# A change to a kernel

A Trainium2 kernel in raw Bass for eight cores. Each change is traced through the code before it is run; then its result is given, and at the end why.

## The inputs

From the reference program:

~~~python
kernel_name = 'mk_seq_preln_d1_jaxref_2048_523892'
def setup_inputs(seed: int = 0):
    np.random.seed(seed)
    _w = jnp.asarray
    def _L0_attn_setup():
        import jax, jax.numpy as jnp
        import numpy as np
        DIM = 2048
        N_HEAD = 16
        HEAD_DIM = DIM // N_HEAD
        key = jax.random.key(seed)
        k1, k2, k3 = jax.random.split(key, 3)
        B, N = (8, 4096)
        x = jax.random.normal(k1, (B, N, DIM), dtype=jnp.float32)
        w_qkv = jax.random.normal(k2, (3 * DIM, DIM), dtype=jnp.float32) * DIM ** (-0.5)
        w_proj = jax.random.normal(k3, (DIM, DIM), dtype=jnp.float32) * DIM ** (-0.5)
        return {'x': x, 'w_qkv': w_qkv, 'w_proj': w_proj}
    _L0_attn_in = _L0_attn_setup()
    def _L0_ffn_setup():
        import jax, jax.numpy as jnp
        import numpy as np
        LHS_BITS = 8
        RHS_BITS = 8
        def fake_quant(x, bits, axes):
            qmax = 2.0 ** (bits - 1) - 1.0
            amax = jnp.max(jnp.abs(x), axis=axes, keepdims=True)
            scale = jnp.where(amax > 0, amax / qmax, jnp.ones_like(amax))
            q = jnp.clip(jnp.round(x / scale), -qmax, qmax) * scale
            return x + jax.lax.stop_gradient(q - x)
        key = jax.random.key(seed)
        k1, k2, k3 = jax.random.split(key, 3)
        B, S, D, F = (4, 2048, 2048, 2048)
        x = jax.random.normal(k1, (B, S, D), dtype=jnp.float32)
        kernel = jax.random.normal(k2, (D, F), dtype=jnp.float32) * (1.0 / np.sqrt(D))
        bias = jax.random.normal(k3, (F,), dtype=jnp.float32) * 0.02
        return {'x': x, 'kernel': kernel, 'bias': bias}
    _L0_ffn_in = _L0_ffn_setup()
    _d = {
        "L0_attn_x": _L0_attn_in["x"],
        "L0_attn_w_qkv": _L0_attn_in["w_qkv"],
        "L0_attn_w_proj": _L0_attn_in["w_proj"],
        "L0_ffn_kernel": _L0_ffn_in["kernel"],
        "L0_ffn_bias": _L0_ffn_in["bias"],
    }
    _x0 = _d["L0_attn_x"]
    _d["L0_attn_x"] = jax.random.normal(jax.random.fold_in(jax.random.key(seed), 1), (1, 8192, 2048), dtype=_x0.dtype)
    del _x0
    return _d
~~~

## The kernel

This version passes the check below.

~~~python
import numpy as np
import ml_dtypes
import concourse.bass as bass
import concourse.mybir as mybir
from concourse.bass_utils import run_bass_kernel_spmd
BF = ml_dtypes.bfloat16
F32 = mybir.dt.float32
BF16 = mybir.dt.bfloat16
AF = mybir.ActivationFunctionType
ALU = mybir.AluOpType
AX = mybir.AxisListType
NL, D, H, HD, E = 1024, 2048, 16, 128, 6144
NT, NC, NE, NG = 8, 16, 48, 32
SCALE = float(HD) ** -0.5
EPS = 1e-5
GUARD = 1e-30
Q = 1.0 / 127.0
MAGIC = 12582912.0
NW = 6
HEADE = 4
TAILE = NW
PREP0 = 10
JOBS = ([(e, 0) for e in range(HEADE)] + [(e, 1) for e in range(HEADE)]
        + [(e, h) for e in range(HEADE, NE - TAILE) for h in range(2)]
        + [(e, 0) for e in range(NE - TAILE, NE)]
        + [(e, 1) for e in range(NE - TAILE, NE)])
NJ = len(JOBS)
JIDX = {jb: j for j, jb in enumerate(JOBS)}
NQ = NJ - TAILE
P0 = TAILE
Y0 = P0 + 32
NS = Y0 + 32
def _qbank(j):
    if j >= NQ:
        return (j - NQ) % 2
    return j % 5 if j < NQ - 10 else j % 3
QBANK = [_qbank(j) for j in range(NJ)]
QPREV = [max([i for i in range(j) if QBANK[i] == QBANK[j]], default=None)
         for j in range(NJ)]
def build_program():
    nc = bass.Bass("TRN2", target_bir_lowering=False)
    d_xatt = nc.dram_tensor("x_att", [NL, D], F32, kind="ExternalInput").ap()
    d_xres = nc.dram_tensor("x_res", [NL, D], F32, kind="ExternalInput").ap()
    d_wqkv = nc.dram_tensor("wqkv", [128 * NE, D], F32, kind="ExternalInput").ap()
    d_wp = nc.dram_tensor("wp", [512, 8192], F32, kind="ExternalInput").ap()
    d_wkT = nc.dram_tensor("wkT", [D, D], F32, kind="ExternalInput").ap()
    d_bias = nc.dram_tensor("bias", [1, D], F32, kind="ExternalInput").ap()
    d_ident = nc.dram_tensor("ident", [128, 128], BF16, kind="ExternalInput").ap()
    d_neg = nc.dram_tensor("neg", [128, 128], BF16, kind="ExternalInput").ap()
    d_out = nc.dram_tensor("out", [NL, D], F32, kind="ExternalOutput").ap()
    d_kq = nc.dram_tensor("kq_spill", [512, 8192], BF16).ap()
    d_bq = nc.dram_tensor("bq_spill", [1, D], F32).ap()
    BASE = 16640
    def A(name, shape, dt, offset):
        return nc.alloc_sbuf_tensor_at(name, shape, dt, offset=BASE + offset)
    aT = A("aT", [128, 16384], BF16, offset=0)
    qT = A("qT", [128, 16384], BF16, offset=32768)
    kT = A("kT", [128, 16384], BF16, offset=65536)
    vT = A("vT", [128, 16384], BF16, offset=98304)
    wpq = [A(f"wpq{u}", [128, 8192], BF16,
             offset=(131072 + 16384 * u) if u < 3 else 0) for u in range(4)]
    wqb = [A(f"wqb{i}", [128, 2048], BF16, offset=180224 + 4096 * i)
           for i in range(NW)]
    Ebuf = [A(f"Ebuf{i}", [128, 512], BF16, offset=204800 + 1024 * i)
            for i in range(2)]
    aTT = [A(f"aTT{i}", [128, 512], BF16, offset=206848 + 1024 * i)
           for i in range(2)]
    V8 = [A(f"V8{i}", [128, 512], BF16, offset=208896 + 1024 * i)
          for i in range(2)]
    ident = A("ident", [128, 128], BF16, offset=210944)
    neg = A("neg", [128, 128], BF16, offset=211200)
    cols = A("cols", [128, 312], F32, offset=211456)
    xbuf = [A(f"xbuf{t}", [128, 2048], F32,
              offset=(131072 + 8192 * t) if t < 6 else (65536 + 8192 * (t - 6)))
            for t in range(NT)]
    abuf = [A(f"abuf{i}", [128, 2048], BF16, offset=81920 + 4096 * i)
            for i in range(4)]
    wkf = [A(f"wkf{i}", [128, 2048], F32, offset=98304 + 8192 * i)
           for i in range(2)]
    kqr = [A(f"kqr{i}", [128, 2048], BF16, offset=114688 + 4096 * i)
           for i in range(2)]
    kqt = [A(f"kqt{i}", [128, 2048], BF16, offset=122880 + 4096 * i)
           for i in range(2)]
    sT = qT
    xqT = A("xqT", [128, 16384], BF16, offset=32768)
    xr = A("xr", [128, 16384], F32, offset=65536)
    kq = [A(f"kq{u}", [128, 8192], BF16,
            offset=16384 if u == 0 else 131072 + 16384 * (u - 1))
          for u in range(4)]
    zb = [A(f"zb{i}", [128, 2048], F32, offset=180224 + 8192 * i)
          for i in range(2)]
    qx = A("qx", [128, 2048], BF16, offset=196608)
    bqb = A("bqb", [128, 2048], F32, offset=202752)
    tt = [A(f"tt{i}", [128, 2048], F32, offset=8192 * i) for i in range(2)]
    def cc(i, n=1):
        return cols[:, i:i + n]
    C_BN = [0, 24]
    C_BN2 = [48, 72]
    C_MV = [96 + 2 * t for t in range(8)]
    C_RS = [112 + t for t in range(8)]
    C_NB = [120 + t for t in range(8)]
    C_KA = [128 + i for i in range(2)]
    C_KS = [130 + i for i in range(17)]
    C_KR = [147 + i for i in range(17)]
    C_NM = [164, 168]
    C_NBX = [172, 176]
    C_DEN = [180, 184]
    C_RD = [188, 192]
    C_MV2 = [196 + 2 * t for t in range(8)]
    C_NMU = [212 + t for t in range(8)]
    C_RS2 = [220 + t for t in range(8)]
    C_AM = [228 + t for t in range(8)]
    C_SC = [236 + t for t in range(8)]
    C_RR = [244 + t for t in range(8)]
    C_SX = [252 + t for t in range(8)]
    C_YM = [260 + 4 * i for i in range(2)]
    C_SY = [268 + t for t in range(8)]
    C_RY = [276 + t for t in range(8)]
    C_EPS = 284
    pF = [nc.alloc_psum_tensor(f"pF{i}", [128, 512], F32) for i in range(5)]
    pH = [nc.alloc_psum_tensor(f"pH{i}", [128, 1024], BF16) for i in range(3)]
    sems, cnt = {}, {}
    def S_(name):
        if name not in sems:
            sems[name] = nc.semaphore(name).__enter__()
            cnt[name] = 0
        return sems[name]
    def inc(instr, name, k=1):
        h = S_(name)
        instr.then_inc(h, k)
        cnt[name] += k
        return (name, cnt[name])
    def wt(eng, handle):
        eng.wait_ge(S_(handle[0]), handle[1])
    def xr_half(b, h):
        c0 = 8192 * h + 1024 * b
        return xr[:, c0:c0 + 1024]
    def xr_quarter(b, u):
        c0 = 8192 * (u // 2) + 1024 * b + 512 * (u % 2)
        return xr[:, c0:c0 + 512]
    def xr_tile(b):
        return xr.rearrange("p (h b c) -> p b h c", h=2, b=8)[:, b, :, :]
    def halves(tile):
        return tile.rearrange("p (h c) -> p h c", h=2)
    def qkv_dst(e, h):
        T = (qT, kT, vT)[e // 16]
        return T.rearrange("p (x i t) -> p i x t", x=128, i=16, t=8)[
            :, e % 16, 64 * h:64 * h + 64, :]
    def qkv_src(j):
        return pF[QBANK[j]][:, :].rearrange("p (x t) -> p x t", x=64, t=8)
    def at_dst(t, hb):
        return aT.rearrange("p (c n) -> p c n", c=NC)[
            :, 8 * hb:8 * hb + 8, 128 * t:128 * (t + 1)]
    def wait_job_evac(eng, j):
        if j % 2 == 0:
            eng.wait_ge(S_("qEvV"), j // 2 + 1)
        else:
            eng.wait_ge(S_("qEvS"), j // 2 + 1)
    def wait_half_evac(eng, i, semV, semS):
        if i % 2 == 0:
            eng.wait_ge(S_(semV), i // 2 + 1)
        else:
            eng.wait_ge(S_(semS), i // 2 + 1)
    with nc.Block() as blk:
        @blk.sync
        def _(sync):
            inc(sync.dma_start(ident[:, :], d_ident[:, :]), "cL", 16)
            inc(sync.dma_start(neg[:, :], d_neg[:, :]), "cL", 16)
            for t in range(NT):
                inc(sync.dma_start(xbuf[t][:, :],
                                   d_xatt[128 * t:128 * (t + 1), :]),
                    f"xL{t}", 16)
            sync.wait_ge(S_("qMM"), 3)
            inc(sync.dma_start(wkf[1][:, :], d_bias.partition_broadcast(128)),
                "bL", 16)
            inc(sync.dma_start(wkf[0][:, :], d_wkT[0:128, :]), "kL0", 16)
            sync.wait_ge(S_("bQ"), 1)
            inc(sync.dma_start(d_bq[:, :], wkf[1][0:1, :]), "bSt", 16)
            sync.wait_ge(S_("bSt"), 16)
            inc(sync.dma_start(wkf[1][:, :], d_wkT[128:256, :]), "kL1", 16)
            for ft in range(NC):
                if ft + 2 < NC:
                    sync.wait_ge(S_("kQ"), ft + 1)
                    inc(sync.dma_start(
                        wkf[ft % 2][:, :],
                        d_wkT[128 * (ft + 2):128 * (ft + 3), :]),
                        f"kL{ft % 2}", 16)
                sync.wait_ge(S_("kEvV"), ft + 1)
                sync.wait_ge(S_("kEvS"), ft + 1)
                u, f4 = ft // 4, ft % 4
                inc(sync.dma_start(
                    d_kq[128 * u:128 * (u + 1), 2048 * f4:2048 * (f4 + 1)],
                    kqt[ft % 2][:, :]), f"kSt{ft % 2}", 16)
            sync.wait_ge(S_("kSt0"), 128)
            sync.wait_ge(S_("kSt1"), 128)
            sync.wait_ge(S_("qMM"), NJ)
            for b in range(NT):
                sync.wait_ge(S_("tS"), 4 * b + 4)
                sync.wait_ge(S_("tV"), 4 * b + 4)
                inc(sync.dma_start(
                    xr_tile(b), d_xres[128 * b:128 * (b + 1), :].rearrange(
                        "p (h c) -> p h c", h=2)), f"xrL{b}", 16)
                if b == 1:
                    inc(sync.dma_start(kq[0][:, :], d_kq[0:128, :]), "kqL0", 16)
            sync.wait_ge(S_("tO"), NG)
            inc(sync.dma_start(bqb[:, :], d_bq.partition_broadcast(128)),
                "bqL", 16)
            for u in range(1, 4):
                sync.wait_ge(S_("pMM"), 28 + u)
                inc(sync.dma_start(kq[u][:, :], d_kq[128 * u:128 * (u + 1), :]),
                    f"kqL{u}", 16)
            for k in range(NT - 1):
                sync.wait_ge(S_("yR"), k + 1)
                inc(sync.dma_start(
                    d_out[128 * k:128 * (k + 1), :].rearrange(
                        "p (h c) -> p h c", h=2), xr_tile(k)), "oS", 16)
            k = NT - 1
            for h in range(2):
                sync.wait_ge(S_("yRh"), h + 1)
                inc(sync.dma_start(
                    d_out[128 * k:128 * (k + 1), 1024 * h:1024 * (h + 1)],
                    xr_half(k, h)), "oS", 16)
            sync.wait_ge(S_("oS"), 16 * (NT + 1))
        @blk.gpsimd
        def _(g):
            def wq_load(e):
                inc(g.dma_start(wqb[e % NW][:, :],
                                d_wqkv[128 * e:128 * (e + 1), :]),
                    f"wL{e % NW}", 16)
            def wp_load(u, i):
                inc(g.dma_start(wpq[u][:, 2048 * i:2048 * (i + 1)],
                                d_wp[128 * u:128 * (u + 1),
                                     2048 * i:2048 * (i + 1)]),
                    f"wpL{u}", 16)
            for e in range(NE):
                if e == 0:
                    g.wait_ge(S_("xL2"), 16)
                elif e == 1:
                    g.wait_ge(S_("xL3"), 16)
                if e >= NW:
                    g.wait_ge(S_("qMM"), JIDX[(e - NW, 1)] + 1)
                wq_load(e)
                if e >= 12 and e % 2 == 0 and (e - 12) // 2 < 12:
                    n = (e - 12) // 2
                    wp_load(n // 4, n % 4)
            g.wait_ge(S_("qMM"), NJ)
            for i in range(4):
                wp_load(3, i)
        @blk.scalar
        def _(s):
            def norm(t):
                s.wait_ge(S_("aVar"), t + 1)
                h = inc(s.activation(cc(C_RS[t]), cc(C_MV[t] + 1), AF.Ln,
                                     bias=cc(C_EPS)), "sS")
                wt(s, h)
                h = inc(s.activation(cc(C_RS[t]), cc(C_RS[t]), AF.Exp,
                                     scale=-0.5), "sS")
                wt(s, h)
                s.wait_ge(S_("aMu"), t + 1)
                h = inc(s.mul(cc(C_NB[t]), cc(C_NB[t]), cc(C_RS[t])), "sS")
                wt(s, h)
                if t >= 4:
                    s.wait_ge(S_("aT"), 2 * (t - 3))
                inc(s.activation(abuf[t % 4][:, :], xbuf[t][:, :], AF.Identity,
                                 bias=cc(C_NB[t]), scale=cc(C_RS[t])), "aN")
            def at_evac(t):
                s.wait_ge(S_("aT"), 2 * t + 2)
                src = pH[(2 * t + 1) % 3][:, :].rearrange("p (c n) -> p c n", c=8)
                inc(s.copy(at_dst(t, 1), src), "aEvS")
            def q_evac(j):
                e, h = JOBS[j]
                s.wait_ge(S_("qMM"), j + 1)
                if e == 32:
                    s.wait_ge(S_("kSt0"), 128)
                    s.wait_ge(S_("kSt1"), 128)
                inc(s.copy(qkv_dst(e, h), qkv_src(j)), "qEvS")
            def k_round(ft):
                s.wait_ge(S_("kSc"), ft + 1)
                inc(s.activation(wkf[ft % 2][:, :], wkf[ft % 2][:, :], AF.Copy,
                                 bias=MAGIC, scale=cc(C_KR[ft])), "kZ")
            def k_evac(ft):
                i = 16 + 2 * ft + 1
                s.wait_ge(S_("kT"), 2 * ft + 2)
                if ft >= 2:
                    s.wait_ge(S_(f"kSt{ft % 2}"), 16 * (ft // 2))
                inc(s.copy(kqt[ft % 2][:, 1024:2048], pH[i % 3][:, :]), "kEvS")
            def exps(g):
                s.wait_ge(S_("vMx"), g + 1)
                if g >= 2:
                    s.wait_ge(S_("tA"), g - 1)
                for j in range(4):
                    cs = slice(128 * j, 128 * (j + 1))
                    i = s.activation(Ebuf[g % 2][:, cs], pF[3 + g % 2][:, cs],
                                     AF.Exp, bias=cc(C_NBX[g % 2] + j),
                                     scale=SCALE,
                                     accum_out=cc(C_DEN[g % 2] + j))
                inc(i, "sEx")
            def att_evac(g):
                s.wait_ge(S_("tA"), g + 1)
                if g >= 2:
                    s.wait_ge(S_("tO"), g - 1)
                inc(s.copy(aTT[g % 2][:, :], pH[g % 2][:, 512:1024]), "sAT")
            def st_evac(g):
                s.wait_ge(S_("tO"), g + 1)
                inc(s.copy(sT[:, 512 * g:512 * (g + 1)], pF[2][:, :]), "sSt")
            def l_center(b):
                s.wait_ge(S_("lMu"), b + 1)
                if b >= 2:
                    s.wait_ge(S_("lQ"), b - 1)
                inc(s.activation(halves(zb[b % 2]), xr_tile(b), AF.Identity,
                                 bias=cc(C_NMU[b])), "lC")
                h = inc(s.activation(cc(C_RS2[b]), cc(C_MV2[b] + 1), AF.Ln,
                                     bias=cc(C_EPS)), "sS")
                wt(s, h)
                inc(s.activation(cc(C_RS2[b]), cc(C_RS2[b]), AF.Exp,
                                 scale=-0.5), "lRs")
            def l_round(b):
                s.wait_ge(S_("lR"), b + 1)
                inc(s.activation(zb[b % 2][:, :], zb[b % 2][:, :], AF.Copy,
                                 bias=MAGIC, scale=cc(C_RR[b])), "lZ")
            def l_evac(b, hb):
                s.wait_ge(S_("lT"), 2 * b + hb + 1)
                c0 = 2048 * b + 1024 * hb
                inc(s.copy(xqT[:, c0:c0 + 1024], pH[2][:, :]), "lEv")
            def y_round(k):
                s.wait_ge(S_("yS"), k + 1)
                inc(s.activation(tt[k % 2][:, :], tt[k % 2][:, :], AF.Copy,
                                 bias=MAGIC, scale=cc(C_RY[k])), "yZ")
            s.wait_ge(S_("aVar0"), 1)
            for t in range(NT):
                norm(t)
                if t >= 1:
                    at_evac(t - 1)
            at_evac(NT - 1)
            for j in range(NQ):
                if j % 2 == 1:
                    q_evac(j)
                ft, ph = (j - PREP0) // 3, (j - PREP0) % 3
                if ph == 1 and 0 <= ft < NC:
                    k_round(ft)
                if ph == 1 and 0 <= ft - 1 < NC:
                    k_evac(ft - 1)
            for sl in range(NS + 2):
                if sl >= 2 and sl - 2 < NG:
                    st_evac(sl - 2)
                if 1 <= sl <= TAILE and (NQ + sl - 1) % 2 == 1:
                    q_evac(NQ + sl - 1)
                if sl < NG:
                    exps(sl)
                if 1 <= sl and sl - 1 < NG:
                    att_evac(sl - 1)
                r = sl - P0 - 5
                if r >= 0 and r % 4 == 0 and r // 4 < NT:
                    l_center(r // 4)
                if r >= 1 and (r - 1) % 4 == 0 and (r - 1) // 4 < NT:
                    l_round((r - 1) // 4)
                if r >= 3 and (r - 3) % 4 == 0 and (r - 3) // 4 < NT:
                    l_evac((r - 3) // 4, 0)
                if r >= 4 and (r - 4) % 4 == 0 and (r - 4) // 4 < NT:
                    l_evac((r - 4) // 4, 1)
                r = sl - Y0 - 5
                if r >= 0 and r % 4 == 0 and r // 4 < NT - 1:
                    y_round(r // 4)
            k = NT - 1
            s.wait_ge(S_("yS"), NT)
            for h in range(2):
                cs = slice(1024 * h, 1024 * (h + 1))
                inc(s.activation(tt[k % 2][:, cs], tt[k % 2][:, cs], AF.Copy,
                                 bias=MAGIC, scale=cc(C_RY[k])), "yZ")
        @blk.vector
        def _(v):
            def stats(t):
                v.wait_ge(S_(f"xL{t}"), 16)
                c0 = C_BN[t % 2]
                for q4 in range(4):
                    h = inc(v.bn_stats(cc(c0 + 6 * q4, 6),
                                       xbuf[t][:, 512 * q4:512 * (q4 + 1)]),
                            "vS")
                wt(v, h)
                h = inc(v.bn_aggr(cc(C_MV[t], 2), cc(c0, 24)), "aVar")
                wt(v, h)
                inc(v.tensor_scalar(cc(C_NB[t]), cc(C_MV[t]), -1.0, None,
                                    ALU.mult), "aMu")
            def at_evac(t):
                v.wait_ge(S_("aT"), 2 * t + 1)
                src = pH[(2 * t) % 3][:, :].rearrange("p (c n) -> p c n", c=8)
                inc(v.tensor_copy(at_dst(t, 0), src), "aEvV")
            def q_evac(j):
                e, h = JOBS[j]
                v.wait_ge(S_("qMM"), j + 1)
                if e == 32:
                    v.wait_ge(S_("kSt0"), 128)
                    v.wait_ge(S_("kSt1"), 128)
                inc(v.tensor_copy(qkv_dst(e, h), qkv_src(j)), "qEvV")
            def scale_of(amax, sc, rc, name):
                h = inc(v.tensor_scalar(sc, amax, Q, GUARD, ALU.mult, ALU.max),
                        "vS")
                wt(v, h)
                return inc(v.reciprocal(rc, sc), name)
            def bias_quant():
                v.wait_ge(S_("bL"), 16)
                h = inc(v.reduce_max(cc(C_KA[1]), wkf[1][:, :], AX.X,
                                     apply_absolute_value=True), "vS")
                wt(v, h)
                h = scale_of(cc(C_KA[1]), cc(C_KS[16]), cc(C_KR[16]), "vS")
                wt(v, h)
                h = inc(v.tensor_scalar(wkf[1][:, :], wkf[1][:, :],
                                        cc(C_KR[16]), MAGIC, ALU.mult, ALU.add),
                        "vS")
                wt(v, h)
                inc(v.tensor_scalar(wkf[1][:, :], wkf[1][:, :], MAGIC,
                                    cc(C_KS[16]), ALU.subtract, ALU.mult), "bQ")
            def k_scale(ft):
                v.wait_ge(S_(f"kL{ft % 2}"), 16 * (ft // 2 + 1))
                h = inc(v.reduce_max(cc(C_KA[ft % 2]), wkf[ft % 2][:, :], AX.X,
                                     apply_absolute_value=True), "vS")
                wt(v, h)
                scale_of(cc(C_KA[ft % 2]), cc(C_KS[ft]), cc(C_KR[ft]), "kSc")
            def k_quant(ft):
                v.wait_ge(S_("kZ"), ft + 1)
                if ft >= 2:
                    v.wait_ge(S_("kT"), 2 * ft - 2)
                inc(v.tensor_scalar(kqr[ft % 2][:, :], wkf[ft % 2][:, :], MAGIC,
                                    cc(C_KS[ft]), ALU.subtract, ALU.mult), "kQ")
            def k_evac(ft):
                i = 16 + 2 * ft
                v.wait_ge(S_("kT"), 2 * ft + 1)
                if ft >= 2:
                    v.wait_ge(S_(f"kSt{ft % 2}"), 16 * (ft // 2))
                inc(v.tensor_copy(kqt[ft % 2][:, 0:1024], pH[i % 3][:, :]),
                    "kEvV")
            def row_max(g):
                v.wait_ge(S_("tS"), g + 1)
                h = inc(v.tensor_reduce(
                    cc(C_NM[g % 2], 4),
                    pF[3 + g % 2].rearrange("p (j n) -> p j n", j=4), AX.X,
                    ALU.max, negate=True), "vS")
                wt(v, h)
                inc(v.tensor_scalar(cc(C_NBX[g % 2], 4), cc(C_NM[g % 2], 4),
                                    SCALE, None, ALU.mult), "vMx")
            def v8_evac(g):
                v.wait_ge(S_("tV"), g + 1)
                if g >= 2:
                    v.wait_ge(S_("tO"), g - 1)
                inc(v.tensor_copy(V8[g % 2][:, :], pH[g % 2][:, 0:512]), "vV8")
            def a_norm(g):
                v.wait_ge(S_("sEx"), g + 1)
                h = inc(v.reciprocal(cc(C_RD[g % 2], 4), cc(C_DEN[g % 2], 4)),
                        "vS")
                wt(v, h)
                e3 = Ebuf[g % 2].rearrange("p (j n) -> p j n", j=4)
                rb = cc(C_RD[g % 2], 4).unsqueeze(2).broadcast_to([128, 4, 128])
                inc(v.tensor_tensor(e3, e3, rb, ALU.mult), "vNm")
            def p_evac(b, u):
                v.wait_ge(S_("pMM"), 4 * b + u + 1)
                if u == 0:
                    v.wait_ge(S_(f"xrL{b}"), 16)
                xq4 = xr_quarter(b, u)
                h = inc(v.tensor_tensor(xq4, pF[(P0 + 4 * b + u) % 2][:, :], xq4,
                                        ALU.add), "pEv")
                wt(v, h)
                return inc(v.bn_stats(cc(C_BN2[b % 2] + 6 * u, 6), xq4), "vS")
            def l_mean(b, h):
                wt(v, h)
                h = inc(v.bn_aggr(cc(C_MV2[b], 2), cc(C_BN2[b % 2], 24)), "vS")
                wt(v, h)
                inc(v.tensor_scalar(cc(C_NMU[b]), cc(C_MV2[b]), -1.0, None,
                                    ALU.mult), "lMu")
            def l_scale(b):
                v.wait_ge(S_("lC"), b + 1)
                h = inc(v.reduce_max(cc(C_AM[b]), zb[b % 2][:, :], AX.X,
                                     apply_absolute_value=True), "vS")
                wt(v, h)
                scale_of(cc(C_AM[b]), cc(C_SC[b]), cc(C_RR[b]), "lR")
                v.wait_ge(S_("lRs"), b + 1)
                inc(v.tensor_tensor(cc(C_SX[b]), cc(C_SC[b]), cc(C_RS2[b]),
                                    ALU.mult), "lSx")
            def l_quant(b):
                v.wait_ge(S_("lZ"), b + 1)
                if b >= 1:
                    v.wait_ge(S_("lT"), 2 * b)
                inc(v.tensor_scalar(qx[:, :], zb[b % 2][:, :], MAGIC, None,
                                    ALU.subtract), "lQ")
            def y_evac(k, u):
                v.wait_ge(S_("yMM"), 4 * k + u + 1)
                if u == 0:
                    v.wait_ge(S_("lSx"), k + 1)
                if k == 0 and u == 0:
                    v.wait_ge(S_("bqL"), 16)
                cs = slice(512 * u, 512 * (u + 1))
                return inc(v.scalar_tensor_tensor(
                    tt[k % 2][:, cs], pF[(4 * k + u) % 4][:, :], cc(C_SX[k]),
                    bqb[:, cs], ALU.mult, ALU.add), "yEv")
            def y_scale(k, h):
                wt(v, h)
                h = inc(v.reduce_max(cc(C_YM[k % 2]), tt[k % 2][:, :], AX.X),
                        "vS")
                wt(v, h)
                scale_of(cc(C_YM[k % 2]), cc(C_SY[k]), cc(C_RY[k]), "yS")
            def y_clamp(k):
                v.wait_ge(S_("yZ"), k + 1)
                return inc(v.tensor_scalar(tt[k % 2][:, :], tt[k % 2][:, :],
                                           MAGIC, MAGIC, ALU.max, ALU.subtract),
                           "vS")
            def y_add(k, h):
                wt(v, h)
                inc(v.scalar_tensor_tensor(xr_tile(k), halves(tt[k % 2]),
                                           cc(C_SY[k]), xr_tile(k), ALU.mult,
                                           ALU.add), "yR")
            inc(v.memset(cc(C_EPS), EPS), "aVar0")
            stats(0)
            for t in range(1, NT):
                stats(t)
                at_evac(t - 1)
            at_evac(NT - 1)
            for j in range(NQ):
                if j % 2 == 0:
                    q_evac(j)
                if j == PREP0 - 4:
                    bias_quant()
                ft, ph = (j - PREP0) // 3, (j - PREP0) % 3
                if ph == 0 and 0 <= ft < NC:
                    k_scale(ft)
                if ph == 0 and 0 <= ft - 1 < NC:
                    k_evac(ft - 1)
                if ph == 2 and 0 <= ft < NC:
                    k_quant(ft)
            h_bn, h_cl = None, None
            for sl in range(NS + 1):
                if sl < NG:
                    row_max(sl)
                f = sl - 1
                if 0 <= f < TAILE and (NQ + f) % 2 == 0:
                    q_evac(NQ + f)
                if P0 <= f < Y0:
                    b, u = (f - P0) // 4, (f - P0) % 4
                    h_bn = p_evac(b, u)
                    if u == 3:
                        l_mean(b, h_bn)
                if Y0 <= f:
                    k, u = (f - Y0) // 4, (f - Y0) % 4
                    h_ev = y_evac(k, u)
                    if u == 3 and k < NT - 1:
                        y_scale(k, h_ev)
                    if k == NT - 1 and u >= 1:
                        if u == 1:
                            wt(v, h_ev)
                            h_y0 = inc(v.reduce_max(
                                cc(C_YM[k % 2] + 1), tt[k % 2][:, 0:1024], AX.X),
                                "vS")
                        if u == 2:
                            wt(v, h_ev)
                            h_y1 = inc(v.reduce_max(
                                cc(C_YM[k % 2] + 2), tt[k % 2][:, 1024:1536],
                                AX.X), "vS")
                if sl < NG:
                    v8_evac(sl)
                    a_norm(sl)
                r = sl - P0 - 5
                if r >= 0 and r % 4 == 0 and r // 4 < NT:
                    l_scale(r // 4)
                if r >= 2 and (r - 2) % 4 == 0 and (r - 2) // 4 < NT:
                    l_quant((r - 2) // 4)
                r = sl - Y0 - 6
                if r >= 0 and r % 4 == 0 and r // 4 < NT - 1:
                    h_cl = y_clamp(r // 4)
                if r >= 1 and (r - 1) % 4 == 0 and (r - 1) // 4 < NT - 1:
                    y_add((r - 1) // 4, h_cl)
            k = NT - 1
            wt(v, h_ev)
            h_y2 = inc(v.reduce_max(cc(C_YM[k % 2] + 3), tt[k % 2][:, 1536:2048],
                                    AX.X), "vS")
            wt(v, h_y2)
            h = inc(v.reduce_max(cc(C_YM[k % 2]), cc(C_YM[k % 2] + 1, 3), AX.X),
                    "vS")
            wt(v, h)
            scale_of(cc(C_YM[k % 2]), cc(C_SY[k]), cc(C_RY[k]), "yS")
            for h2 in range(2):
                cs = slice(1024 * h2, 1024 * (h2 + 1))
                v.wait_ge(S_("yZ"), k + 1 + h2)
                h = inc(v.tensor_scalar(tt[k % 2][:, cs], tt[k % 2][:, cs],
                                        MAGIC, MAGIC, ALU.max, ALU.subtract),
                        "vS")
                wt(v, h)
                inc(v.scalar_tensor_tensor(xr_half(k, h2), tt[k % 2][:, cs],
                                           cc(C_SY[k]), xr_half(k, h2), ALU.mult,
                                           ALU.add), "yRh")
        @blk.tensor
        def _(tn):
            def a_transpose(t):
                tn.wait_ge(S_("aN"), t + 1)
                for hb in range(2):
                    i = 2 * t + hb
                    if i >= 3:
                        wait_half_evac(tn, i - 3, "aEvV", "aEvS")
                    for j in range(8):
                        c = 8 * hb + j
                        tr = tn.transpose(pH[i % 3][:, 128 * j:128 * (j + 1)],
                                          abuf[t % 4][:, 128 * c:128 * (c + 1)],
                                          ident[:, :])
                    inc(tr, "aT")
            def q_part(j, c0, c1):
                e, h = JOBS[j]
                if c0 == 0:
                    if h == 0:
                        tn.wait_ge(S_(f"wL{e % NW}"), 16 * (e // NW + 1))
                    if QPREV[j] is not None:
                        wait_job_evac(tn, QPREV[j])
                for c in range(c0, c1):
                    mm = tn.matmul(pF[QBANK[j]][:, :],
                                   wqb[e % NW][:, 128 * c:128 * (c + 1)],
                                   aT[:, 1024 * c + 512 * h:
                                      1024 * c + 512 * (h + 1)],
                                   start=(c == 0), stop=(c == NC - 1))
                if c1 == NC:
                    inc(mm, "qMM")
            def k_transpose(ft):
                tn.wait_ge(S_("kQ"), ft + 1)
                for hb in range(2):
                    i = 16 + 2 * ft + hb
                    if i - 3 < 16:
                        wait_half_evac(tn, i - 3, "aEvV", "aEvS")
                    else:
                        wait_half_evac(tn, i - 19, "kEvV", "kEvS")
                    for j in range(8):
                        c = 8 * hb + j
                        tr = tn.transpose(pH[i % 3][:, 128 * j:128 * (j + 1)],
                                          kqr[ft % 2][:, 128 * c:128 * (c + 1)],
                                          ident[:, :])
                    inc(tr, "kT")
            def scores(g):
                if g == 0:
                    tn.wait_ge(S_("qEvV"), NQ // 2)
                    tn.wait_ge(S_("qEvS"), NQ // 2)
                if g == 16:
                    tn.wait_ge(S_("qEvV"), NJ // 2)
                    tn.wait_ge(S_("qEvS"), NJ // 2)
                if g >= 2:
                    tn.wait_ge(S_("sEx"), g - 1)
                for j in range(4):
                    out = pF[3 + g % 2][:, 128 * j:128 * (j + 1)]
                    c0 = 512 * g + 128 * j
                    tn.matmul(out, ident[:, :], neg[:, :], start=True, stop=False)
                    mm = tn.matmul(out, qT[:, c0:c0 + 128], kT[:, c0:c0 + 128],
                                   start=False, stop=True)
                inc(mm, "tS")
            def v_transpose(g):
                if g == 0:
                    tn.wait_ge(S_("kEvV"), NC)
                    tn.wait_ge(S_("kEvS"), NC)
                if g >= 2:
                    tn.wait_ge(S_("vV8"), g - 1)
                for j in range(4):
                    c0 = 512 * g + 128 * j
                    tr = tn.transpose(pH[g % 2][:, 128 * j:128 * (j + 1)],
                                      vT[:, c0:c0 + 128], ident[:, :])
                inc(tr, "tV")
            def a_transp(g):
                tn.wait_ge(S_("vNm"), g + 1)
                if g >= 2:
                    tn.wait_ge(S_("sAT"), g - 1)
                for j in range(4):
                    tr = tn.transpose(pH[g % 2][:, 512 + 128 * j:640 + 128 * j],
                                      Ebuf[g % 2][:, 128 * j:128 * (j + 1)],
                                      ident[:, :])
                inc(tr, "tA")
            def av(g):
                tn.wait_ge(S_("sAT"), g + 1)
                tn.wait_ge(S_("vV8"), g + 1)
                if g >= 1:
                    tn.wait_ge(S_("sSt"), g)
                for j in range(4):
                    cs = slice(128 * j, 128 * (j + 1))
                    mm = tn.matmul(pF[2][:, cs], V8[g % 2][:, cs],
                                   aTT[g % 2][:, cs], start=True, stop=True)
                inc(mm, "tO")
            def p_part(b, u, c0, c1):
                f = P0 + 4 * b + u
                if c0 == 0:
                    if u == 0:
                        tn.wait_ge(S_("sSt"), 4 * b + 4)
                    if b == 0:
                        tn.wait_ge(S_(f"wpL{u}"), 64)
                    if f - 2 < P0:
                        wait_job_evac(tn, NQ + f - 2)
                    else:
                        tn.wait_ge(S_("pEv"), f - 2 - P0 + 1)
                for m in range(c0, c1):
                    mm = tn.matmul(pF[f % 2][:, :],
                                   sT[:, 2048 * b + 128 * m:
                                      2048 * b + 128 * (m + 1)],
                                   wpq[u][:, 512 * m:512 * (m + 1)],
                                   start=(m == 0), stop=(m == NC - 1))
                if c1 == NC:
                    inc(mm, "pMM")
            def l_transpose(b, hb):
                if hb == 0:
                    tn.wait_ge(S_("lQ"), b + 1)
                if b + hb > 0:
                    tn.wait_ge(S_("lEv"), 2 * b + hb)
                for j in range(8):
                    c = 8 * hb + j
                    tr = tn.transpose(pH[2][:, 128 * j:128 * (j + 1)],
                                      qx[:, 128 * c:128 * (c + 1)], ident[:, :])
                inc(tr, "lT")
            def y_part(k, u, c0, c1):
                y = 4 * k + u
                if c0 == 0:
                    if u == 0:
                        tn.wait_ge(S_("lEv"), 2 * k + 2)
                    if k == 0:
                        tn.wait_ge(S_(f"kqL{u}"), 16)
                    if y == 0:
                        tn.wait_ge(S_("pEv"), 32)
                        tn.wait_ge(S_("sSt"), NG)
                        tn.wait_ge(S_("sEx"), NG)
                    if y >= 4:
                        tn.wait_ge(S_("yEv"), y - 3)
                w = kq[u].rearrange("p (f c n) -> p c f n", f=4, c=NC, n=128)
                for c in range(c0, c1):
                    mm = tn.matmul(pF[y % 4][:, :],
                                   xqT[:, 2048 * k + 128 * c:
                                       2048 * k + 128 * (c + 1)],
                                   w[:, c, :, :],
                                   start=(c == 0), stop=(c == NC - 1))
                if c1 == NC:
                    inc(mm, "yMM")
            tn.wait_ge(S_("cL"), 32)
            for t in range(4):
                a_transpose(t)
            tn.wait_ge(S_("aEvV"), 4)
            tn.wait_ge(S_("aEvS"), 4)
            for j in range(NQ):
                if j == HEADE:
                    tn.wait_ge(S_("aEvV"), NT)
                    tn.wait_ge(S_("aEvS"), NT)
                q_part(j, 0, NC)
                if j < HEADE:
                    a_transpose(4 + j)
                ft, ph = (j - PREP0) // 3, (j - PREP0) % 3
                if ph == 0 and 0 <= ft - 1 < NC:
                    k_transpose(ft - 1)
            for sl in range(NS):
                if sl < NG:
                    scores(sl)
                for half in range(2):
                    c0, c1 = 8 * half, 8 * half + 8
                    if sl < P0:
                        q_part(NQ + sl, c0, c1)
                    elif sl < Y0:
                        p_part((sl - P0) // 4, (sl - P0) % 4, c0, c1)
                    else:
                        y_part((sl - Y0) // 4, (sl - Y0) % 4, c0, c1)
                    if half == 0 and sl < NG:
                        v_transpose(sl)
                    if half == 0 and 1 <= sl <= NG:
                        a_transp(sl - 1)
                    if half == 1 and 1 <= sl <= NG:
                        av(sl - 1)
                    r = sl - P0 - 7
                    if half == 1 and r >= 0 and r % 4 == 0 and r // 4 < NT:
                        l_transpose(r // 4, 0)
                    if (half == 1 and r >= 1 and (r - 1) % 4 == 0
                            and (r - 1) // 4 < NT):
                        l_transpose((r - 1) // 4, 1)
    return nc
_CACHE = {}
def _host_inputs(L0_attn_x, L0_attn_w_qkv, L0_attn_w_proj, L0_ffn_kernel,
                 L0_ffn_bias):
    x = np.ascontiguousarray(np.asarray(L0_attn_x, dtype=np.float32)[0])
    Wqkv = np.asarray(L0_attn_w_qkv, dtype=np.float32)
    Wqkv = np.ascontiguousarray(
        Wqkv.reshape(NE, 128, NC, 128).transpose(0, 3, 2, 1)).reshape(128 * NE, D)
    Wp = np.asarray(L0_attn_w_proj, dtype=np.float32).reshape(4, 512, NC, 128)
    Wp = np.ascontiguousarray(Wp.transpose(0, 3, 2, 1)).reshape(512, 8192)
    WkT = np.ascontiguousarray(np.asarray(L0_ffn_kernel, dtype=np.float32).T)
    biasr = np.ascontiguousarray(
        np.asarray(L0_ffn_bias, dtype=np.float32).reshape(1, D))
    ident = np.eye(128, dtype=np.float32).astype(BF)
    m = np.full((128, 128), -1e30, dtype=np.float32)
    for t in range(8):
        m[t::8, t::8] = 0.0
    neg = m.astype(BF)
    a8 = np.arange(8)
    a16 = np.arange(16)
    toks = (128 * a8[:, None, None] + a16[None, :, None]
            + 16 * a8[None, None, :]).reshape(-1)
    in_maps, rows_all = [], []
    for k in range(8):
        rows = (a16[None, :, None] * 512 + 64 * k + 8 * a8[:, None, None]
                + a8[None, None, :]).reshape(-1)
        rows_all.append(rows)
        in_maps.append({
            "x_att": np.ascontiguousarray(x[1024 * k + toks]),
            "x_res": np.ascontiguousarray(x[rows]),
            "wqkv": Wqkv, "wp": Wp, "wkT": WkT, "bias": biasr,
            "ident": ident, "neg": neg,
        })
    return in_maps, rows_all
def kernel(L0_attn_x, L0_attn_w_qkv, L0_attn_w_proj, L0_ffn_kernel, L0_ffn_bias):
    in_maps, rows_all = _host_inputs(L0_attn_x, L0_attn_w_qkv, L0_attn_w_proj,
                                     L0_ffn_kernel, L0_ffn_bias)
    if "p" not in _CACHE:
        _CACHE["p"] = build_program()
    res = run_bass_kernel_spmd(_CACHE["p"], in_maps, core_ids=list(range(8)))
    out = np.empty((1, 8192, 2048), dtype=np.float32)
    for k in range(8):
        out[0, rows_all[k]] = res.results[k]["out"]
    return out
~~~

## The check

Each version is built for the chip and then run in the instruction-level simulator with its race detector on. The run must end, and the outputs must be finite and agree with the reference within bounds. A version can fail by a data race, a semaphore race, a deadlock, NaN or inf, wrong values, a read of memory that it has not written, or a refusal by the build. The simulator fills memory that was never written with NaN and refuses most reads of bytes that still belong to an earlier tile.

## Change 1, to the kernel above

~~~diff
--- before.py
+++ after.py
@@ -117,6 +117,7 @@
     C_SY = [268 + t for t in range(8)]
     C_RY = [276 + t for t in range(8)]
     C_EPS = 284
+    C_NMG = 286
     pF = [nc.alloc_psum_tensor(f"pF{i}", [128, 512], F32) for i in range(5)]
     pH = [nc.alloc_psum_tensor(f"pH{i}", [128, 1024], BF16) for i in range(3)]
     sems, cnt = {}, {}
@@ -132,9 +133,6 @@
         return (name, cnt[name])
     def wt(eng, handle):
         eng.wait_ge(S_(handle[0]), handle[1])
-    def xr_half(b, h):
-        c0 = 8192 * h + 1024 * b
-        return xr[:, c0:c0 + 1024]
     def xr_quarter(b, u):
         c0 = 8192 * (u // 2) + 1024 * b + 512 * (u % 2)
         return xr[:, c0:c0 + 512]
@@ -149,8 +147,9 @@
     def qkv_src(j):
         return pF[QBANK[j]][:, :].rearrange("p (x t) -> p x t", x=64, t=8)
     def at_dst(t, hb):
-        return aT.rearrange("p (c n) -> p c n", c=NC)[
-            :, 8 * hb:8 * hb + 8, 128 * t:128 * (t + 1)]
+        n0 = 128 * (t % 4)
+        return aT.rearrange("p (h c n) -> p h c n", h=2, c=NC)[
+            :, t // 4, 8 * hb:8 * hb + 8, n0:n0 + 128]
     def wait_job_evac(eng, j):
         if j % 2 == 0:
             eng.wait_ge(S_("qEvV"), j // 2 + 1)
@@ -193,14 +192,14 @@
                     kqt[ft % 2][:, :]), f"kSt{ft % 2}", 16)
             sync.wait_ge(S_("kSt0"), 128)
             sync.wait_ge(S_("kSt1"), 128)
-            sync.wait_ge(S_("qMM"), NJ)
             for b in range(NT):
                 sync.wait_ge(S_("tS"), 4 * b + 4)
                 sync.wait_ge(S_("tV"), 4 * b + 4)
                 inc(sync.dma_start(
                     xr_tile(b), d_xres[128 * b:128 * (b + 1), :].rearrange(
                         "p (h c) -> p h c", h=2)), f"xrL{b}", 16)
-                if b == 1:
+                if b == 2:
+                    sync.wait_ge(S_("qMM"), NJ)
                     inc(sync.dma_start(kq[0][:, :], d_kq[0:128, :]), "kqL0", 16)
             sync.wait_ge(S_("tO"), NG)
             inc(sync.dma_start(bqb[:, :], d_bq.partition_broadcast(128)),
@@ -215,12 +214,12 @@
                     d_out[128 * k:128 * (k + 1), :].rearrange(
                         "p (h c) -> p h c", h=2), xr_tile(k)), "oS", 16)
             k = NT - 1
-            for h in range(2):
-                sync.wait_ge(S_("yRh"), h + 1)
+            for i, u in enumerate((3, 2, 0, 1)):
+                sync.wait_ge(S_("yRq"), i + 1)
                 inc(sync.dma_start(
-                    d_out[128 * k:128 * (k + 1), 1024 * h:1024 * (h + 1)],
-                    xr_half(k, h)), "oS", 16)
-            sync.wait_ge(S_("oS"), 16 * (NT + 1))
+                    d_out[128 * k:128 * (k + 1), 512 * u:512 * (u + 1)],
+                    xr_quarter(k, u)), "oS", 16)
+            sync.wait_ge(S_("oS"), 16 * (NT + 3))
         @blk.gpsimd
         def _(g):
             def wq_load(e):
@@ -240,10 +239,9 @@
                 if e >= NW:
                     g.wait_ge(S_("qMM"), JIDX[(e - NW, 1)] + 1)
                 wq_load(e)
-                if e >= 12 and e % 2 == 0 and (e - 12) // 2 < 12:
-                    n = (e - 12) // 2
-                    wp_load(n // 4, n % 4)
-            g.wait_ge(S_("qMM"), NJ)
+                if 33 <= e < 45:
+                    wp_load((e - 33) // 4, (e - 33) % 4)
+            g.wait_ge(S_("qMM"), NQ)
             for i in range(4):
                 wp_load(3, i)
         @blk.scalar
@@ -327,6 +325,7 @@
                 inc(s.activation(tt[k % 2][:, :], tt[k % 2][:, :], AF.Copy,
                                  bias=MAGIC, scale=cc(C_RY[k])), "yZ")
             s.wait_ge(S_("aVar0"), 1)
+            inc(s.activation(cc(C_EPS + 1), cc(C_EPS), AF.Ln), "sS")
             for t in range(NT):
                 norm(t)
                 if t >= 1:
@@ -341,8 +340,8 @@
                 if ph == 1 and 0 <= ft - 1 < NC:
                     k_evac(ft - 1)
             for sl in range(NS + 2):
-                if sl >= 2 and sl - 2 < NG:
-                    st_evac(sl - 2)
+                if sl >= 3 and sl - 3 < NG:
+                    st_evac(sl - 3)
                 if 1 <= sl <= TAILE and (NQ + sl - 1) % 2 == 1:
                     q_evac(NQ + sl - 1)
                 if sl < NG:
@@ -362,11 +361,15 @@
                 if r >= 0 and r % 4 == 0 and r // 4 < NT - 1:
                     y_round(r // 4)
             k = NT - 1
+            s.wait_ge(S_("vNmg"), 1)
             s.wait_ge(S_("yS"), NT)
-            for h in range(2):
-                cs = slice(1024 * h, 1024 * (h + 1))
-                inc(s.activation(tt[k % 2][:, cs], tt[k % 2][:, cs], AF.Copy,
-                                 bias=MAGIC, scale=cc(C_RY[k])), "yZ")
+            for u in range(2):
+                cs = slice(512 * u, 512 * (u + 1))
+                h = inc(s.activation(tt[k % 2][:, cs], tt[k % 2][:, cs], AF.Copy,
+                                     bias=MAGIC, scale=cc(C_RY[k])), "sS")
+                wt(s, h)
+                inc(s.activation(tt[k % 2][:, cs], tt[k % 2][:, cs], AF.Relu,
+                                 bias=cc(C_NMG)), "yQ")
         @blk.vector
         def _(v):
             def stats(t):
@@ -508,6 +511,7 @@
                                            cc(C_SY[k]), xr_tile(k), ALU.mult,
                                            ALU.add), "yR")
             inc(v.memset(cc(C_EPS), EPS), "aVar0")
+            inc(v.memset(cc(C_NMG), -MAGIC), "vNmg")
             stats(0)
             for t in range(1, NT):
                 stats(t)
@@ -553,8 +557,9 @@
                             h_y1 = inc(v.reduce_max(
                                 cc(C_YM[k % 2] + 2), tt[k % 2][:, 1024:1536],
                                 AX.X), "vS")
+                if 1 <= sl <= NG:
+                    v8_evac(sl - 1)
                 if sl < NG:
-                    v8_evac(sl)
                     a_norm(sl)
                 r = sl - P0 - 5
                 if r >= 0 and r % 4 == 0 and r // 4 < NT:
@@ -575,16 +580,21 @@
                     "vS")
             wt(v, h)
             scale_of(cc(C_YM[k % 2]), cc(C_SY[k]), cc(C_RY[k]), "yS")
-            for h2 in range(2):
-                cs = slice(1024 * h2, 1024 * (h2 + 1))
-                v.wait_ge(S_("yZ"), k + 1 + h2)
-                h = inc(v.tensor_scalar(tt[k % 2][:, cs], tt[k % 2][:, cs],
-                                        MAGIC, MAGIC, ALU.max, ALU.subtract),
-                        "vS")
-                wt(v, h)
-                inc(v.scalar_tensor_tensor(xr_half(k, h2), tt[k % 2][:, cs],
-                                           cc(C_SY[k]), xr_half(k, h2), ALU.mult,
-                                           ALU.add), "yRh")
+            for u in (3, 2, 0, 1):
+                cs = slice(512 * u, 512 * (u + 1))
+                tu = tt[k % 2][:, cs]
+                if u >= 2:
+                    h = inc(v.tensor_scalar(tu, tu, cc(C_RY[k]), MAGIC, ALU.mult,
+                                            ALU.add), "vS")
+                    wt(v, h)
+                    h = inc(v.tensor_scalar(tu, tu, MAGIC, MAGIC, ALU.max,
+                                            ALU.subtract), "vS")
+                    wt(v, h)
+                else:
+                    v.wait_ge(S_("yQ"), u + 1)
+                xq4 = xr_quarter(k, u)
+                inc(v.scalar_tensor_tensor(xq4, tu, cc(C_SY[k]), xq4, ALU.mult,
+                                           ALU.add), "yRq")
         @blk.tensor
         def _(tn):
             def a_transpose(t):
@@ -609,8 +619,8 @@
                 for c in range(c0, c1):
                     mm = tn.matmul(pF[QBANK[j]][:, :],
                                    wqb[e % NW][:, 128 * c:128 * (c + 1)],
-                                   aT[:, 1024 * c + 512 * h:
-                                      1024 * c + 512 * (h + 1)],
+                                   aT[:, 8192 * h + 512 * c:
+                                      8192 * h + 512 * (c + 1)],
                                    start=(c == 0), stop=(c == NC - 1))
                 if c1 == NC:
                     inc(mm, "qMM")
@@ -678,7 +688,7 @@
                 f = P0 + 4 * b + u
                 if c0 == 0:
                     if u == 0:
-                        tn.wait_ge(S_("sSt"), 4 * b + 4)
+                        tn.wait_ge(S_("sSt"), 4 * b + 3)
                     if b == 0:
                         tn.wait_ge(S_(f"wpL{u}"), 64)
                     if f - 2 < P0:
@@ -686,6 +696,8 @@
                     else:
                         tn.wait_ge(S_("pEv"), f - 2 - P0 + 1)
                 for m in range(c0, c1):
+                    if u == 0 and m == 12:
+                        tn.wait_ge(S_("sSt"), 4 * b + 4)
                     mm = tn.matmul(pF[f % 2][:, :],
                                    sT[:, 2048 * b + 128 * m:
                                       2048 * b + 128 * (m + 1)],
@@ -751,12 +763,11 @@
                         p_part((sl - P0) // 4, (sl - P0) % 4, c0, c1)
                     else:
                         y_part((sl - Y0) // 4, (sl - Y0) % 4, c0, c1)
-                    if half == 0 and sl < NG:
-                        v_transpose(sl)
                     if half == 0 and 1 <= sl <= NG:
+                        v_transpose(sl - 1)
                         a_transp(sl - 1)
-                    if half == 1 and 1 <= sl <= NG:
-                        av(sl - 1)
+                    if half == 1 and 2 <= sl <= NG + 1:
+                        av(sl - 2)
                     r = sl - P0 - 7
                     if half == 1 and r >= 0 and r % 4 == 0 and r // 4 < NT:
                         l_transpose(r // 4, 0)
~~~

### Trace

1. Hunks in order.
   - `C_NMG = 286` takes a new column of `cols`, and `xr_half` is removed.
   - `at_dst` and the `q_part` operand re-lay `aT` as [half, c, 512].
   - sync: `qMM >= NJ` moves from before the `xr` loads to before the `kq[0]` load at b == 2. The last output leaves in quarters on `yRq`, and the final `oS` wait becomes 16*(NT+3).
   - gpsimd: `wpq[0..2]` loads move to e = 33..44. `wpq[3]` waits `qMM >= NQ`.
   - scalar: a warm-up Ln writes column 285. `st_evac` moves one slot later. The tail does Copy then Relu on quarters 0 and 1, with `yQ`.
   - vector: a memset writes column 286 (`vNmg`). `v8_evac` moves one slot later. The tail handles quarters 3, 2, 0, 1.
   - tensor: `sSt` waits of `p_part` are split. `v_transpose(sl - 1)` now sits directly before `a_transp(sl - 1)`. `av` moves to `av(sl - 2)`.

2. Columns and removed names. `cols` has 312 columns, so 285 and 286 fit and no other constant uses them (C_RY ends at 283, C_EPS is 284). `xr_half` was used only in the two tail pieces, and both were replaced by `xr_quarter`. For u = 0..3 that gives element offsets 0, 512, 8192, 8704 plus 1024b, matching output columns 512u. No stale name is left.

3. `aT` layout. 16384 elements = 2 x 16 x 512. Tile t writes half t//4, columns 128*(t%4); t = 0 goes to half 0 column 0, t = 7 to half 1 column 384. `q_part` reads `8192 * h + 512 * c`, width 512. Writer and reader agree, and the first jobs (h = 0) need only tiles 0..3, covered by `aEvV >= 4` and `aEvS >= 4`.

4. Is `wpq[3]` loaded over live `aT`? It covers bytes 0..16383, exactly half 0. NJ = 4+4+76+6+6 = 96 and NQ = 90. Jobs 90..95 are all `(e, 1)`, reading bytes 16384..32767. `g.wait_ge(S_("qMM"), NQ)` therefore covers every half-0 reader. `kq[0]` at 16384 still waits `qMM >= NJ`. Closed.

5. `wpq[0..2]` at e = 33..44: (e-33)//4 is 0, 1, 2, with four pieces each, so `wpL` reaches 64 each. The bytes are `xbuf[0..5]`, consumed long before `qMM` reaches the count for e-6 = 27. Closed.

6. Does removing the early `qMM >= NJ` let an `xr` load meet tail evacuations? Tail jobs write `vT` for h = 1, columns 8192 up, which are groups 16..31. Tiles b = 0..3 cover groups 0..15. Tile 4 waits `tS >= 20`, and `scores(16)` waits `qEvV`/`qEvS` at NJ//2 = 48. `scores(0)` waits 45 on each for the earlier jobs. The pair `tS`, `tV` covers reads of the overlaid `kT` and `vT`. Closed.

7. Slot order for deadlock. In slot 2 the tensor queue has scores(2), v_transpose(1), a_transp(1), av(0). av(0) needs `sAT` 1 (scalar slot 1) and `vV8` 1 (vector slot 1). In slot 3, av(1) needs `sSt` 1, from st_evac(0) at the start of scalar slot 3. `p_part(0, 0)` in slot 6 needs `sSt` 3, then 4 at m = 12; av(3) was issued in slot 5 and st_evac(3) opens scalar slot 6. At b = 7, slot 34, av(31) is in slot 33 and st_evac(31) in scalar slot 34. m < 12 reads only groups 4b..4b+2, since each group has 512 columns. No cycle.

8. PSUM bank `pH[g % 2]`: [128, 1024] BF16 is 2 KiB, one bank. `v_transpose(g)` writes columns 0:512, then `a_transp(g)` writes 512:1024. What orders `v8_evac(g)`, reading 0:512, against `a_transp(g)`? Formerly vector ran `v8_evac(sl)` then `a_norm(sl)`, and a_transp waited `vNm >= g + 1`, so the evacuation came first. Now a_norm(g) runs in vector slot g and v8_evac(g) in slot g+1. `vNm >= g + 1` no longer implies that v8_evac(g) ended; `sAT >= g - 1` concerns g-2. After `tV`, VectorE may read the bank while TensorE writes its other half, and `att_evac(g)` on ScalarE may read it too. The Trainium skill's PSUM page states that two engines in one bank and quadrant collide even at disjoint columns. First case: g = 0 in slot 1. This is a bank conflict. The byte ranges are disjoint, so a detector working on bytes alone would not see it.

9. Vector tail. The sequence is `scale_of(cc(C_YM[k % 2]), cc(C_SY[k]), cc(C_RY[k]), "yS")`. Inside, `C_SY` is written, then `wt(v, h)`, then `return inc(v.reciprocal(rc, sc), name)`. The returned handle is dropped. The next vector instruction, u = 3, is `v.tensor_scalar(tu, tu, cc(C_RY[k]), MAGIC, ALU.mult, ALU.add)`, which reads column C_RY[7] = 283.
   Is there any wait between? `if u >= 2` has none; `yQ` is waited on only for u = 0 and 1. The old loop began with `v.wait_ge(S_("yZ"), k + 1 + h2)`, which followed scalar's `yS >= NT`, so `C_RY` was settled; moreover vector did not read `C_RY` itself. Now it does, directly behind the reciprocal.
   The Trainium skill's vector-engine page says that the drain does not make a same-engine read-after-write safe, and reports a per-partition statistic read stale by the next op without a semaphore. So column 283 is written and read with nothing ordering the two, on every schedule.

10. Other tail places. `tu` of u = 3 was written by y_evac(7, 3), settled by `wt(v, h_ev)`. `C_SY` was waited on. Later steps on `tu` have their waits. Scalar's quarters 0, 1 are disjoint from vector's 2, 3. Scalar's Relu of value minus MAGIC matches max-then-subtract, and `vNmg` orders its bias. `yRq` counts to 4 in the order 3, 2, 0, 1 that sync uses. The total is 16*(7+4) = 176 = 16*11. The warm-up Ln waits `aVar0`, and its `sS` increment stays in engine order.

11. Weighing. Layout, loads, slots and semaphore counts hold. Two unordered pairs are left: the bank sharing of `pH[g % 2]` from slot 1, visible only if banks are compared, and the reciprocal to `tensor_scalar` hazard on `C_RY[7]`, certain in the code. Both belong to the same class, so a race report is the expected first failure.

Verdict before the run: it fails with a data race (chance of passing: 4 in 100).

### Result

The version failed with a data race.

~~~text
PsumBankConflict: PSUM bank conflict (core 0): DVE READ(pH0) and the earlier PE WRITE(pH0) both use PSUM bank 5, partitions 0-31, and nothing orders them: the earlier instruction is PE instruction #1872 and engine DVE is only synchronized with PE instructions through #1868.
Prior Instruction I-4347 :  PE Matmult out=[dt.bfloat16@pH0_set+896:[[1024, 128], [1, 128]]] in=[dt.bfloat16@ident_63_set:[[128, 128], [1, 128]], dt.bfloat16@Ebuf0_57_set+384:[[512, 128], [1, 128]]] start_tensor_calc=True stop_tensor_calc=True is_transpose=True tile_size=(128, 128) tile_position=(0, 0)  update:S[tA]++1
Current Instruction I-1495 : DVE TensorCopy out=[dt.bfloat16@V80_61_set:[[512, 128], [1, 512]]] in=[dt.bfloat16@pH0_set:[[1024, 128], [1, 512]]]  update:S[vV8]++1
~~~

## Trying a fix

Step 8 found this pair: DVE `v8_evac` reads `pH0` while PE #1872, the last `a_transp` transpose, writes it at +896; DVE had waited only through #1868. A `vV8` wait in `a_transp` restores that order, and through `tA` orders `att_evac` too. Step 9's reciprocal on `C_RY` needs its own wait.

~~~diff
--- before.py
+++ after.py
@@ -580,5 +580,6 @@
                     "vS")
             wt(v, h)
-            scale_of(cc(C_YM[k % 2]), cc(C_SY[k]), cc(C_RY[k]), "yS")
+            h = scale_of(cc(C_YM[k % 2]), cc(C_SY[k]), cc(C_RY[k]), "yS")
+            wt(v, h)
             for u in (3, 2, 0, 1):
                 cs = slice(512 * u, 512 * (u + 1))
@@ -668,4 +669,5 @@
             def a_transp(g):
                 tn.wait_ge(S_("vNm"), g + 1)
+                tn.wait_ge(S_("vV8"), g + 1)
                 if g >= 2:
                     tn.wait_ge(S_("sAT"), g - 1)
~~~

`v8_evac(g)` now ends before `a_transp(g)` writes the bank, and `att_evac(g)` follows through `tA`. The new wait needs vector slot g+1, whose evacuation needs only `tV` from the transpose just before and an older `tO`, so no cycle forms. The `yS` wait settles `C_RY[7]` before quarter 3 reads it. No count changes. The remaining risk is a further fault in the moved loads or the tail that the first report hid. Chance of passing: 88 in 100.

The patched version passed the check.

The run confirms that both waits let the program end with right values; it does not test the `yS` wait alone, and the patched version was not run on a chip. The patch cures the fault. PE now waits for the evacuation of V between its two transpose groups. Another place: `tA` awaited in `v8_evac`, `vV8` in `att_evac`. The `tV` and the older `tO` that the forecast names are the copy's own waits; in vector's queue `row_max(sl)` and the `q_evac` or `p_evac` of the slot come first.

## Why change 1 failed

The rule that decides the case comes from the message and from the Trainium skill's PSUM page: two engines that access disjoint columns of one bank and quadrant at once still collide. Before the change, vector ran the copy of a group ahead of `a_norm` of the same group, so the `vNm` wait covered both. That page reports wrong data and an error for colliding accesses, so on a chip the result could be wrong if the two overlap in time; this version was not run on one.

The trace in hindsight. Step 8 decided it and holds. The PE instructions count out to its first case: 128 + 1440 + 256 = 1824 before the slots, 24 in slot 0, then 8 scores, 8 matmuls and 4 V transposes give 1868, and the transposes of `a_transp(0)` end at 1872. The result settles that the checker compares banks, not bytes alone. Step 9's second fault, the reciprocal into `C_RY` read by the next `tensor_scalar`, is present in the failing code, but the conflict was reported first. The patched version closes it with `wt(v, h)`, so no run shows what the check would have said of it alone.

To carry over. When an evacuation from PSUM is moved past another instruction on its engine, check whether a semaphore of that other instruction was the only thing keeping another engine's later access, read or write, to the same bank and quadrant behind the evacuation, disjoint columns included.
